# A change to a kernel

A Trainium2 kernel in raw Bass. Each change is traced through the code before it is run; then its result is given, and at the end why.

## The inputs

From the reference program:

~~~python
kernel_name = 'mk_conv_attn_hybrid_d2_conv_nhwc128_r4_824e5c'
~~~

The reference program's inputs, by name, type and shape:

~~~text
x: float32 [16, 16, 16, 32]
L0_conv_w_qkv: float32 [32, 384]
L0_conv_w_out: float32 [128, 32]
L0_conv_b_out: float32 [32]
L0_conv_g_ln: float32 [32]
L0_conv_b_ln: float32 [32]
L1_attn_Wq: float32 [32, 32]
L1_attn_Wk: float32 [32, 32]
L1_attn_Wv: float32 [32, 32]
L1_ffn_W: float32 [32, 32]
L1_ffn_V: float32 [32, 32]
L1_ffn_gamma: float32 [32]
L1_ffn_beta: float32 [32]
~~~

## The kernel

This version passes the check below. Parts that the changes do not touch are left out, as marked.

~~~python
from contextlib import ExitStack
import numpy as np
import concourse.bass as bass
from concourse import mybir
ALU = mybir.AluOpType
ACT = mybir.ActivationFunctionType
F32 = mybir.dt.float32
BF16 = mybir.dt.bfloat16
I32 = mybir.dt.int32
AX_X = mybir.AxisListType.X
P = 128
def conv_attn_rnn(nc, x, w_qkv, w_out, b_out, g_ln, b_ln, w_q, w_k, w_v, w_ffn, v_ffn, gamma, beta, out):
    B, HH, WW, C = x.shape
    T = HH * WW
    G = P // C
    R = B // G
    HALVES = T // P
    HEADS = w_out.shape[0] // C
    TW = HALVES * P
    TB = G * HALVES
    ATTN_SCALE = float(C) ** -0.5
    MASKED = -1e30
    EPS = 1e-5
    assert (P, G, R, HALVES, HEADS) == (128, 4, 4, 2, 4)
    STRIDE = 4
    CHUNKS = T // STRIDE
    WARM = 12
    LEAD = -(-WARM // STRIDE)
    STEPS = WARM + STRIDE
    CHAINS = 2
    RPC = R // CHAINS
    KEEP = {"inputs": 6, "input 1": 1, "input 2": 2, "value weights": 2,
            "queries 0": 2, "queries 1": 1, "keys 0": 2, "keys 1": 1,
            "projection 1": 3, "weights 0": 3, "turn 2": 3, "projection 2": 2,
            "second turns": 15, "second turn": 3, "batch statistics": 4, "scan": 9}
    AGREE = 2.0 ** -20
    with ExitStack() as ctx:
        def sb(name, shape, dt=F32):
            return ctx.enter_context(nc.sbuf_tensor(name, shape, dt))
        def sem(name):
            return ctx.enter_context(nc.semaphore(name))
        bank = [ctx.enter_context(nc.psum_tensor(f"bank{i}", [P, 512], F32)) for i in range(8)]
        x_tok = sb("x_tok", [P, HALVES, R, G, C])
        wqk4 = sb("wqk4", [P, 2 * P])
        wqk4_b = sb("wqk4_b", [P, 2 * P], BF16)
        wout_sb = sb("wout_sb", [P, C])
        wout_sum = sb("wout_sum", [P, 1])
        wout_c = sb("wout_c", [P, C])
        wout_bd = sb("wout_bd", [P, HEADS, C])
        wv_t = sb("wv_t", [P, 2, 2, C])
        proj = sb("proj", [P, HEADS, 2 * C + 2])
        brow = sb("brow", [P, C])
        bsum = sb("bsum", [P, 1])
        gln_bc = sb("gln_bc", [P, C])
        bln_bc = sb("bln_bc", [P, C])
        w_raw = sb("w_raw", [C, 3 * P + 5 * C + 2])
        small4 = sb("small4", [P, 5 * C + 2])
        gam4 = small4[:, 5 * C:5 * C + 1]
        bet4 = small4[:, 5 * C + 1:5 * C + 2]
        small_bd = sb("small_bd", [P, 5, G, C])
        wvT_bd = sb("wvT_bd", [P, P])
        wT_bd = sb("wT_bd", [P, P])
        vT_bd = sb("vT_bd", [P, P])
        score_bd = sb("score_bd", [P, P])
        table_in = sb("table_in", [P, 1])
        idle_b = sb("idle_b", [P, 512], BF16)
        ident = sb("ident", [P, P])
        ident_b = sb("ident_b", [P, P], BF16)
        rep_id = sb("rep_id", [C, G, C])
        negid_b = sb("negid_b", [P, P], BF16)
        blockmask = sb("blockmask", [P, HEADS, C])
        groupavg = sb("groupavg", [P, G, C])
        ones_f = sb("ones_f", [P, 1])
        halfneg = sb("halfneg", [P, 8])
        sel32 = sb("sel32", [P, 8, P], BF16)
        sel4 = sb("sel4", [P, G, P], BF16)
        sel8 = sb("sel8", [P, 8, P], BF16)
        mask_ts = sb("mask_ts", [P, P], BF16)
        mask_st = sb("mask_st", [P, P], BF16)
        gn_stats = sb("gn_stats", [P, R, 6])
        gn_mv = sb("gn_mv", [P, R, 2])
        gn_ve = sb("gn_ve", [P, R])
        gn_rs = sb("gn_rs", [P, R])
        xnT = sb("xnT", [P, R, TW])
        xnT_b = sb("xnT_b", [P, R, TW], BF16)
        xn1 = sb("xn1", [P, R, HALVES, G, 2 * C])
        xb = sb("xb", [P, R, G * HALVES, C])
        qmax_b = sb("qmax_b", [P, R, HALVES, G, HEADS], BF16)
        kmax_b = sb("kmax_b", [P, R, G], BF16)
        qshift = sb("qshift", [P, R, P], BF16)
        kshift = sb("kshift", [P, R, P], BF16)
        eqk = sb("eqk", [P, R, G, 512])
        gram = sb("gram", [P, R, 2, P])
        ksum_r = sb("ksum_r", [P, R, G])
        ctxn = sb("ctxn", [P, 2, G, C])
        ctxo = sb("ctxo", [P, R, G, P + HEADS])
        qsum_r = sb("qsum_r", [P, R, G, HALVES * HEADS])
        z4 = sb("z4", [P, R, G * HALVES, HEADS * C])
        z = sb("z", [P, R, G * HALVES, C])
        zg = sb("zg", [P, R, G * HALVES, C])
        sq = sb("sq", [P, 2, R, G * HALVES, C])
        ln_sum = sb("ln_sum", [P, 3, R, G * HALVES])
        ln_mean = sb("ln_mean", [P, 3, R, G * HALVES])
        ln_ve = sb("ln_ve", [P, 3, R, G * HALVES])
        ln_rs = sb("ln_rs", [P, 3, R, G * HALVES])
        ln_sd = sb("ln_sd", [P, R, G * HALVES])
        t1 = sb("t1", [P, R, G * HALVES, C])
        tc = sb("tc", [P, 2, R, G * HALVES, C])
        tn = sb("tn", [P, 2, R, HALVES, G, C])
        tnT = sb("tnT", [P, R, TW])
        tnT_b = sb("tnT_b", [P, R, TW], BF16)
        uT = sb("uT", [P, R, TW])
        uT_b = sb("uT_b", [P, R, TW], BF16)
        v1 = sb("v1", [P, R, HALVES, G, 2 * C])
        smax_b = sb("smax_b", [P, R, HALVES, G], BF16)
        sshift = sb("sshift", [P, R, P], BF16)
        probsT = eqk[:, :, :, 0:3 * P]
        pvT = z4[:].rearrange("p r k c -> p r (k c)")[:, :, 0:2 * TW].rearrange("p r (b t) -> p r b t", b=2)
        psum_r = sb("psum_r", [P, R, G * HALVES])
        attn = sb("attn", [P, R, G * HALVES, C])
        t2 = sb("t2", [P, R, G * HALVES, C])
        tn2T = sb("tn2T", [P, R, TW])
        wxT = sb("wxT", [P, R, TW])
        bn_stats = sb("bn_stats", [P, R, 6])
        bn_mv = sb("bn_mv", [P, 2])
        bn_sc = sb("bn_sc", [P, 8])
        wxn = sb("wxn", [P, STRIDE, R, CHUNKS])
        ys = sb("ys", [P, R, CHUNKS, STRIDE])
        warm = sb("warm", [P, WARM, R, CHUNKS])
        out_tok = sb("out_tok", [P, R, G, HALVES, C])
        diff = sb("diff", [P, R, CHUNKS - 1])
        worst = sb("worst", [P, 2])
        again = sb("again", [1, 1], I32)
        state = sb("state", [P, R, STRIDE])
        s_x = [sem(f"s_x{r}") for r in range(R)]
        s_wraw = sem("s_wraw")
        s_wsmall = sem("s_wsmall")
        s_rep = sem("s_rep")
        s_wqk4 = sem("s_wqk4")
        s_small4 = sem("s_small4")
        s_wout = sem("s_wout")
        s_lnp = sem("s_lnp")
        s_ident = sem("s_ident")
        s_idle = sem("s_idle")
        s_rows = sem("s_rows")
        s_const = sem("s_const")
        s_pool = sem("s_pool")
        s_dve = sem("s_dve")
        s_xT = sem("s_xT")
        s_gnve = sem("s_gnve")
        s_gnrs = sem("s_gnrs")
        s_xnT = sem("s_xnT")
        s_xnTb = sem("s_xnTb")
        s_xnk = sem("s_xnk")
        s_xn1 = sem("s_xn1")
        s_xb = sem("s_xb")
        s_wqkb = sem("s_wqkb")
        s_wprep = sem("s_wprep")
        s_wpe = sem("s_wpe")
        s_wev = sem("s_wev")
        s_maxA = sem("s_maxA")
        s_redA = sem("s_redA")
        s_negA = sem("s_negA")
        s_shA = sem("s_shA")
        s_qk = sem("s_qk")
        s_expA = sem("s_expA")
        s_gram = sem("s_gram")
        s_gramS = sem("s_gramS")
        s_ctx = sem("s_ctx")
        s_ctxS = sem("s_ctxS")
        s_out = sem("s_out")
        s_z4 = sem("s_z4")
        s_z = sem("s_z")
        s_t1 = sem("s_t1")
        s_sqin = [sem(f"s_sqin{n}") for n in range(3)]
        s_sq = [sem(f"s_sq{n}") for n in range(3)]
        s_ve = [sem(f"s_ve{n}") for n in range(3)]
        s_rs = [sem(f"s_rs{n}") for n in range(3)]
        s_sd = sem("s_sd")
        s_tn = [sem(f"s_tn{n}") for n in range(2)]
        s_T = sem("s_T")
        s_tnT = sem("s_tnT")
        s_tnTb = sem("s_tnTb")
        s_u = sem("s_u")
        s_uT = sem("s_uT")
        s_uTb = sem("s_uTb")
        s_v1 = sem("s_v1")
        s_maxB = sem("s_maxB")
        s_redB = sem("s_redB")
        s_negB = sem("s_negB")
        s_shB = sem("s_shB")
        s_st = sem("s_st")
        s_expB = sem("s_expB")
        s_pv = sem("s_pv")
        s_pvT = sem("s_pvT")
        s_pvk = sem("s_pvk")
        s_attn = sem("s_attn")
        s_T2 = sem("s_T2")
        s_tn2T = sem("s_tn2T")
        s_wx = sem("s_wx")
        s_wxS = sem("s_wxS")
        s_bnst = sem("s_bnst")
        s_bnin = sem("s_bnin")
        s_bnsc = sem("s_bnsc")
        s_bnp = sem("s_bnp")
        s_bnve = sem("s_bnve")
        s_bnrs = sem("s_bnrs")
        s_wxn = sem("s_wxn")
        s_pre = [sem(f"s_pre{c}") for c in range(CHAINS)]
        s_y = [sem(f"s_y{c}") for c in range(CHAINS)]
        s_yT = sem("s_yT")
        s_fin = sem("s_fin")
        s_stored = sem("s_stored")
        s_worst = sem("s_worst")
        s_votes = sem("s_votes")
        s_flag = sem("s_flag")
        s_mm = sem("s_mm")
        s_state = sem("s_state")
        s_kept = sem("s_kept")
        def place(s):
            at = (s - WARM) // STRIDE
            return (s - WARM) % STRIDE, at, max(0, -at)
        def step_by_step(engine):
            engine.wait_ge(s_flag, 1)
            return engine.If(engine.value_load(again[0:1, 0:1], min_val=0, max_val=P) > 0)
        xbank = [bank[4], bank[5], bank[6], bank[5]]
        assert R == 4
        tbank = [bank[4], bank[5], bank[5], bank[5]]
        vbank = [bank[7], bank[7], bank[7], bank[5]]
        wbank = [bank[4], bank[4], bank[4], bank[7]]
        def neg_banks(r):
            return (bank[7], bank[7]) if r == 0 else (bank[5], bank[5])
        block = ctx.enter_context(nc.Block())
        @block.sync
        def _(sp):
            def load(r):
                for h in range(HALVES):
                    sp.dma_start(x_tok[:, h, r],
                                 x.rearrange("b (h q) w c -> h (q w) b c", h=HALVES)[h, :, G * r:G * (r + 1)])\
                        .then_inc(s_x[r], 16)
# ... lines 241 to 251 left out
            for n, w in enumerate((gamma, beta)):
                at = 3 * P + 5 * C + n
                sp.dma_start(w_raw[:, at:at + 1], w.rearrange("(c a) -> c a", a=1)).then_inc(s_wsmall, 16)
            def store(time):
                for r in range(R):
                    sp.wait_ge(s_fin, time * R + r + 1)
                    sp.dma_start(out.rearrange("b (h q) w c -> (q w) (b h) c", h=HALVES)[:, TB * r:TB * (r + 1)],
                                 out_tok[:, r].rearrange("p g h c -> p (g h) c")).then_inc(s_stored, 16)
# ... lines 260 to 265 left out
        def _(pool):
            count = [0]
            def link(ins):
                count[0] += 1
                ins.then_inc(s_pool, 1)
                pool.wait_ge(s_pool, count[0])
            def select(t, op, fill, base, pattern, mult=1):
                return pool.affine_select(out=t, in_=t, compare_op=op, fill=fill, base=base,
                                          pattern=pattern, channel_multiplier=mult)
# ... lines 275 to 280 left out
            def gn(r):
                pool.wait_ge(s_gnve, r + 1)
                pool.tensor_tensor(gn_rs[:, r:r + 1], gn_ve[:, r:r + 1], halfneg[:, 0:1], ALU.pow).then_inc(s_gnrs, 1)
            def gn_cast(r):
                pool.wait_ge(s_xnT, r + 1)
                pool.tensor_copy(xnT_b[:, r], xnT[:, r]).then_inc(s_xnTb, 1)
# ... lines 287 to 314 left out
            def heads(r):
                pool.wait_ge(s_z4, G * (r + 1))
                link(pool.tensor_tensor(z4[:, r, :, 0:2 * C], z4[:, r, :, 0:2 * C], z4[:, r, :, 2 * C:4 * C], ALU.add))
                pool.tensor_tensor(z[:, r], z4[:, r, :, 0:C], z4[:, r, :, C:2 * C], ALU.add).then_inc(s_z, 1)
                pool.wait_ge(s_z, r + 1)
                link(pool.tensor_tensor(zg[:, r], z[:, r], gln_bc[:, None, :].broadcast_to([P, 8, C]), ALU.mult))
            def power(n, r):
                pool.wait_ge(s_ve[n], r + 1)
                pool.tensor_tensor(ln_rs[:, n, r], ln_ve[:, n, r], halfneg[:], ALU.pow).then_inc(s_rs[n], 1)
                if n == 0:
                    pool.wait_ge(s_rs[0], r + 1)
                    link(pool.tensor_tensor(zg[:, r], zg[:, r],
                                            ln_rs[:, 0, r][:, :, None].broadcast_to([P, G * HALVES, C]), ALU.mult))
                    pool.tensor_tensor(t1[:, r], zg[:, r], xb[:, r], ALU.add).then_inc(s_t1, 1)
# ... lines 329 to 351 left out
        def _(act):
            def evac(dst, src, ready, n, done):
                act.wait_ge(ready, n)
                act.copy(dst, src).then_inc(done, 1)
            evac(wqk4[:], bank[0][:, 0:2 * P], s_rep, 1, s_wqk4)
            def xn1_out(r):
                evac(xn1[:, r, :, :, 0:C], xbank[r][:, 0:256].rearrange("p (h g c) -> p h g c", h=2, g=G),
                     s_xnk, r + 1, s_xn1)
            def exp_a(r):
                for g in range(G):
                    act.wait_ge(s_qk, r * G + g + 1)
                    act.activation(eqk[:, r, g], bank[g][:], ACT.Exp).then_inc(s_expA, 1)
            def square(n, src, r):
                act.wait_ge(s_sqin[n], r + 1)
                act.activation(sq[:, n % 2, r], src[:, r], ACT.Square).then_inc(s_sq[n], 1)
            def square_z(r):
                act.wait_ge(s_z, r + 1)
                act.activation(sq[:, 0, r], z[:, r], ACT.Square).then_inc(s_sq[0], 1)
            def gram_out(r):
                evac(gram[:, r].rearrange("p b n -> p (b n)"), bank[4][:, 0:2 * P], s_gram, r + 1, s_gramS)
            def turned(r):
                evac(tnT[:, r], tbank[r][:, 0:TW], s_T, r + 1, s_tnT)
                evac(tnT_b[:, r], tbank[r][:, 0:TW], s_T, r + 1, s_tnTb)
            def projected(r):
                evac(uT_b[:, r], bank[6][:, 0:TW], s_u, r + 1, s_uTb)
                evac(uT[:, r], bank[6][:, 0:TW], s_u, r + 1, s_uT)
                evac(v1[:, r, :, :, 0:C], bank[6][:, 256:512].rearrange("p (h g c) -> p h g c", h=2, g=G),
                     s_u, r + 1, s_v1)
            def values_out(r):
                evac(pvT[:, r], vbank[r][:].rearrange("p (b t) -> p b t", b=2), s_pv, 2 * (r + 1), s_pvT)
            def exp_b(r):
                for g in range(G):
                    act.wait_ge(s_st, r * G + g + 1)
                    act.activation(probsT[:, r, g], bank[g][:, 0:3 * P], ACT.Exp).then_inc(s_expB, 1)
            def turned_2(r):
                evac(tn2T[:, r], wbank[r][:, 0:TW], s_T2, r + 1, s_tn2T)
            def ffn_out(r):
                if r == R - 1:
                    act.wait_ge(s_bnst, R)
                evac(wxT[:, r], wbank[r][:, 0:TW], s_wx, r + 1, s_wxS)
            def deviation(r):
                act.wait_ge(s_ve[2], r + 1)
                act.activation(ln_sd[:, r], ln_ve[:, 2, r], ACT.Sqrt).then_inc(s_sd, 1)
            def square_1(r):
                square(1, tc[:, 0], r)
            def square_2(r):
                square(2, tc[:, 1], r)
# ... lines 399 to 449 left out
            for s in range(STEPS):
                m, at, j0 = place(s)
                for c in range(CHAINS):
                    rr = slice(c * RPC, (c + 1) * RPC)
# ... lines 454 to 473 left out
        def _(dve):
            count = [0]
            def link(ins):
                count[0] += 1
                ins.then_inc(s_dve, 1)
                dve.wait_ge(s_dve, count[0])
# ... lines 480 to 491 left out
            def gn_stats_of(r):
                dve.wait_ge(s_xT, r + 1)
                link(dve.bn_stats(gn_stats[:, r], xbank[r][:, 0:TW]))
                link(dve.bn_aggr(gn_mv[:, r], gn_stats[:, r]))
                dve.tensor_scalar(gn_ve[:, r:r + 1], gn_mv[:, r, 1:2], EPS, None, ALU.add).then_inc(s_gnve, 1)
            def gn_apply(r):
                dve.wait_ge(s_gnrs, r + 1)
                dve.tensor_scalar(xnT[:, r], xbank[r][:, 0:TW], gn_mv[:, r, 0:1], gn_rs[:, r:r + 1],
                                  ALU.subtract, ALU.mult).then_inc(s_xnT, 1)
            def weights_1():
# ... lines 502 to 513 left out
                for a in range(2):
                    at = 2 * C * a + C
                    dve.tensor_scalar(proj[at:at + 1, 0, C * a:C * (a + 1)], brow[at:at + 1, :], bsum[at:at + 1, 0:1],
                                      None, ALU.subtract)
                    dve.memset(proj[at:at + 1, :, 2 * C + a:2 * C + a + 1], 1.0)
            def weights_2():
                dve.wait_ge(s_wpe, 1)
                dve.tensor_copy(wv_t[:, :, 0, :], bank[7][:, None, 0:C].broadcast_to([P, 2, C])).then_inc(s_wev, 1)
            def weights_3():
                dve.wait_ge(s_wpe, 2)
                for a in range(2):
                    ins = dve.tensor_copy(proj[2 * C * a:2 * C * a + C, :, C * a:C * (a + 1)],
                                          bank[7][2 * C * a:2 * C * a + C, 0:P].rearrange("p (e c) -> p e c", e=HEADS))
                ins.then_inc(s_wev, 1)
            def weights_4():
                dve.wait_ge(s_small4, 1)
                dve.tensor_tensor(small_bd[:], small4[:, 0:5 * C].rearrange("p (n c) -> p n c", n=5)[:, :, None, :]
                                  .broadcast_to([P, 5, G, C]), blockmask[:, None].broadcast_to([P, 5, G, C]),
                                  ALU.mult).then_inc(s_wprep, 1)
            def weights_5():
                dve.wait_ge(s_wpe, 3)
                dve.tensor_scalar(score_bd[:], bank[7][:, 0:P], ATTN_SCALE, None, ALU.mult)
                dve.tensor_copy(wvT_bd[:], bank[7][:, P:2 * P])
                dve.tensor_copy(wT_bd[:], bank[7][:, 2 * P:3 * P])
                dve.tensor_copy(vT_bd[:], bank[7][:, 3 * P:4 * P]).then_inc(s_wev, 1)
                dve.memset(v1[:, :, :, :, C + 1:], 0.0)
                dve.memset(v1[:, :, :, :, C:C + 1], 1.0)
                dve.memset(warm[:, :, :, 0:LEAD], 0.0).then_inc(s_rows, 1)
            def max_a(r):
                for g in range(G):
                    dve.wait_ge(s_maxA, r * G + g + 1)
                    dve.tensor_reduce(qmax_b[:, r, :, g, :],
                                      bank[g][:, 0:256].rearrange("p (h e d) -> p h e d", h=2, d=C), AX_X, ALU.max)
                    dve.tensor_reduce(kmax_b[:, r, g:g + 1], bank[g][:, 256:512], AX_X, ALU.max).then_inc(s_redA, 1)
            def shift_a(r):
                dve.wait_ge(s_negA, r + 1)
                dve.tensor_copy(qshift[0:32, r], neg_banks(r)[0][0:32, 384:])
                dve.tensor_copy(kshift[0:G, r], neg_banks(r)[1][0:G, 256:384]).then_inc(s_shA, 1)
            def contexts(r):
                m = bank[5][:, 0:2 * (2 * C + 2)].rearrange("p (b n) -> p b n", b=2)
                dve.wait_ge(s_ctx, r + 1)
                link(dve.reciprocal(ksum_r[:, r].rearrange("p (b a) -> p b a", b=2), m[:, :, 2 * C:2 * C + 2]))
                link(dve.tensor_tensor(ctxn[:, r % 2].rearrange("p (b a) c -> p b a c", b=2),
                                       m[:, :, 0:2 * C].rearrange("p b (a c) -> p b a c", a=2),
                                       ksum_r[:, r].rearrange("p (b a) -> p b a", b=2)[:, :, :, None]
                                       .broadcast_to([P, 2, 2, C]), ALU.mult))
                for b in range(2):
                    gs = slice(2 * b, 2 * b + 2)
                    dve.tensor_tensor(ctxo[:, r, gs, 0:P].rearrange("p g (e c) -> p g e c", e=HEADS),
                                      ctxn[:, r % 2, gs, None, :].broadcast_to([P, 2, HEADS, C]),
                                      blockmask[:, None].broadcast_to([P, 2, HEADS, C]), ALU.mult).then_inc(s_ctxS, 1)
            def heads(r, gs):
                for g in gs:
                    dve.wait_ge(s_out, r * G + g + 1)
                    o = bank[(7, 4)[g % 2]][:, 0:264].rearrange("p (h n) -> p h n", h=2)
                    rq = qsum_r[:, r, g].rearrange("p (h e) -> p h e", h=2)
                    link(dve.reciprocal(rq, o[:, :, P:P + HEADS]))
                    dve.tensor_tensor(z4[:, r].rearrange("p (h g) (e c) -> p g h e c", h=2, e=HEADS)[:, g],
                                      o[:, :, 0:P].rearrange("p h (e c) -> p h e c", e=HEADS),
                                      rq[:, :, :, None].broadcast_to([P, 2, HEADS, C]), ALU.mult).then_inc(s_z4, 1)
            def bc(t):
                return t[:, :, None].broadcast_to([P, G * HALVES, C])
            def variance(n, r):
                dve.wait_ge(s_sq[n], r + 1)
                link(dve.tensor_reduce(ln_sum[:, n, r], sq[:, n % 2, r], AX_X, ALU.add))
                dve.tensor_scalar(ln_ve[:, n, r], ln_sum[:, n, r], 1.0 / C, EPS, ALU.mult, ALU.add).then_inc(s_ve[n], 1)
            def center(n, src, r):
                link(dve.tensor_reduce(ln_mean[:, n, r], src[:, r], AX_X, ALU.add))
                link(dve.tensor_scalar(ln_mean[:, n, r], ln_mean[:, n, r], 1.0 / C, None, ALU.mult))
                dve.tensor_tensor(tc[:, n - 1, r], src[:, r], bc(ln_mean[:, n, r]), ALU.subtract).then_inc(s_sqin[n], 1)
            def normalize(n, r):
                if n == 2 and r >= 2:
                    dve.wait_ge(s_sd, r - 1)
                    link(dve.reciprocal(ln_rs[:, n, r], ln_sd[:, r]))
                else:
                    dve.wait_ge(s_rs[n], r + 1)
                dve.tensor_tensor(tn[:, n - 1, r].rearrange("p h g c -> p (h g) c"), tc[:, n - 1, r],
                                  bc(ln_rs[:, n, r]), ALU.mult).then_inc(s_tn[n - 1], 1)
            def gain(r):
                dve.wait_ge(s_t1, r + 1)
                center(1, t1, r)
            def max_b(r):
                for g in range(G):
                    dve.wait_ge(s_maxB, r * G + g + 1)
                    dve.tensor_reduce(smax_b[:, r, 0, g:g + 1], bank[g][:, 0:P], AX_X, ALU.max)
                    dve.tensor_reduce(smax_b[:, r, 1, g:g + 1], bank[g][:, P:3 * P], AX_X, ALU.max).then_inc(s_redB, 1)
            def shift_b(r):
                dve.wait_ge(s_negB, r + 1)
                dve.tensor_copy(sshift[0:8, r], bank[5][0:8, 0:P]).then_inc(s_shB, 1)
            def attend(r):
                dve.wait_ge(s_pvk, r + 1)
                pv = vbank[r][:].rearrange("p (k n) -> p k n", n=2 * C)
                link(dve.reciprocal(psum_r[:, r], pv[:, :, C]))
                dve.tensor_tensor(attn[:, r], pv[:, :, 0:C], bc(psum_r[:, r]), ALU.mult).then_inc(s_attn, 1)
            def add_attention(r):
                dve.wait_ge(s_attn, r + 1)
                link(dve.tensor_tensor(t2[:, r], attn[:, r], t1[:, r], ALU.add))
                center(2, t2, r)
            def wx_stats(r):
                dve.wait_ge(s_wx if r == R - 1 else s_wxS, r + 1)
                dve.bn_stats(bn_stats[:, r], wbank[r][:, 0:TW] if r == R - 1 else wxT[:, r]).then_inc(s_bnst, 1)
            gn_stats_of(0)
            dve.wait_ge(s_wqk4, 1)
            dve.tensor_copy(wqk4_b[:], wqk4[:]).then_inc(s_wqkb, 1)
            gn_apply(0)
            dve.wait_ge(s_xnT, 1)
            dve.tensor_copy(xnT_b[:, 0], xnT[:, 0]).then_inc(s_xnTb, 1)
            gn_stats_of(1)
            gn_apply(1)
            gn_stats_of(2)
            max_a(0)
            weights_2()
            gn_apply(2)
            shift_a(0)
            gn_stats_of(3)
            weights_1()
            gn_apply(3)
            weights_3()
            for r in range(R):
                if r == 3:
                    normalize(1, 0)
                if r >= 1:
                    contexts(r - 1)
                if r == 2:
                    variance(0, 0)
                if r + 1 < R:
                    max_a(r + 1)
                if r == 0:
                    weights_4()
                if r >= 1:
                    heads(r - 1, (0,))
                if r + 1 < R:
                    shift_a(r + 1)
                if r == 0:
                    weights_5()
                if r == 2:
                    gain(0)
                if r >= 1:
                    heads(r - 1, (1,))
                if r == 2:
                    variance(1, 0)
                if r == 3:
                    variance(0, 1)
                if r >= 1:
                    heads(r - 1, (2,))
                if r >= 1:
                    heads(r - 1, (3,))
            max_b(0)
            gain(1)
            shift_b(0)
            variance(1, 1)
            variance(0, 2)
            contexts(3)
            normalize(1, 1)
            heads(3, range(G))
            gain(2)
            max_b(1)
            variance(1, 2)
            shift_b(1)
            normalize(1, 2)
            variance(0, 3)
            gain(3)
            variance(1, 3)
            max_b(2)
            normalize(1, 3)
            attend(0)
            shift_b(2)
            add_attention(0)
            variance(2, 0)
            normalize(2, 0)
            max_b(3)
            attend(1)
            shift_b(3)
            add_attention(1)
            wx_stats(0)
            variance(2, 1)
            normalize(2, 1)
            attend(2)
            add_attention(2)
            attend(3)
            variance(2, 2)
            add_attention(3)
            normalize(2, 2)
            variance(2, 3)
            wx_stats(1)
            normalize(2, 3)
            wx_stats(2)
            wx_stats(3)
            dve.wait_ge(s_bnst, R)
            link(dve.bn_aggr(bn_mv[:], bn_stats[:].rearrange("p r n -> p (r n)")))
            dve.scalar_tensor_tensor(out=bn_mv[:, 1:2], in0=bn_mv[:, 0:1], scalar=bn_mv[:, 0:1], in1=bn_mv[:, 1:2],
                                     op0=ALU.mult, op1=ALU.add).then_inc(s_bnin, 1)
            dve.wait_ge(s_bnp, 1)
            dve.tensor_scalar(bn_sc[:, 2:3], bank[6][:, 0:1], -1.0, None, ALU.mult)
            link(dve.tensor_scalar(bn_sc[:, 3:4], bank[6][:, 1:2], EPS, None, ALU.add))
            dve.scalar_tensor_tensor(out=bn_sc[:, 0:1], in0=bank[6][:, 0:1], scalar=bn_sc[:, 2:3],
                                     in1=bn_sc[:, 3:4], op0=ALU.mult, op1=ALU.add).then_inc(s_bnve, 1)
            dve.wait_ge(s_bnrs, 1)
            link(dve.tensor_tensor(bn_sc[:, 4:5], bn_sc[:, 1:2], gam4, ALU.mult))
            dve.scalar_tensor_tensor(out=bn_sc[:, 6:7], in0=bn_sc[:, 4:5], scalar=bn_sc[:, 2:3], in1=bet4,
                                     op0=ALU.mult, op1=ALU.add).then_inc(s_bnsc, 1)
            dve.wait_ge(s_bnsc, 1)
            dve.wait_ge(s_wxS, R)
            for s in range(1, STRIDE + 1):
                m = place(s)[0]
                dve.tensor_scalar(wxn[:, m], wxT[:].rearrange("p r (j m) -> p m r j", m=STRIDE)[:, m],
                                  bn_sc[:, 4:5], bn_sc[:, 6:7], ALU.mult, ALU.add).then_inc(s_wxn, 1)
            def residual(time):
                for r in range(R):
                    dve.wait_ge(s_yT, time * R + r + 1)
                    dve.tensor_tensor(
                        out_tok[:, r].rearrange("p g h c -> p h g c"),
                        bank[4 + r][:, 0:TW].rearrange("p (h g c) -> p h g c", h=HALVES, g=G),
                        t2[:, r].rearrange("p (h g) c -> p h g c", h=HALVES), ALU.add).then_inc(s_fin, 1)
            dve.memset(state[:, :, STRIDE - 1:], 0.0).then_inc(s_state, 1)
            residual(0)
            link(dve.tensor_tensor(diff[:], warm[:, WARM - 1, :, 1:], ys[:, :, 0:CHUNKS - 1, STRIDE - 1], ALU.subtract))
            link(dve.tensor_tensor(diff[:], diff[:], diff[:], ALU.mult))
            link(dve.tensor_reduce(worst[:, 0:1], diff[:].rearrange("p r j -> p (r j)"), AX_X, ALU.max))
            dve.tensor_scalar(worst[:, 1:2], worst[:, 0:1], AGREE ** 2, None, ALU.is_gt).then_inc(s_worst, 1)
            dve.wait_ge(s_votes, 1)
            dve.tensor_copy(again[:], bank[0][0:1, 0:1]).then_inc(s_flag, 1)
            with step_by_step(dve):
                dve.wait_ge(s_stored, 16 * R)
                residual(1)
        @block.tensor
        def _(pe):
            def rows(t, g):
                return t[C * g:C * (g + 1)]
            def keep_awake(place_of_wait, at=7):
                for _ in range(KEEP[place_of_wait]):
                    pe.matmul(bank[at][:], idle_b[:, 0:P], idle_b[:], start=True, stop=True)
            rep = rep_id[:].rearrange("p g c -> p (g c)")
            def x_in(r):
                pe.wait_ge(s_x[r], 16 * HALVES)
                if r == 3:
                    pe.wait_ge(s_xn1, 2)
                for h in range(HALVES):
                    ins = pe.transpose(xbank[r][:, h * P:(h + 1) * P], x_tok[:, h, r].rearrange("p g c -> p (g c)"),
                                       ident[:])
                ins.then_inc(s_xT, 1)
            def x_back(r):
                pe.wait_ge(s_xnT, r + 1)
                for h in range(HALVES):
                    ins = pe.transpose(xbank[r][:, h * P:(h + 1) * P], xnT[:, r, h * P:(h + 1) * P], ident[:])
                ins.then_inc(s_xnk, 1)
            def value_weights():
                pe.transpose(bank[7][:, 0:C], w_raw[:, 2 * P:3 * P], ident[0:C, 0:C]).then_inc(s_wpe, 1)
            def projection():
                pe.wait_ge(s_wev, 1)
                pe.wait_ge(s_wprep, 1)
                pe.matmul(bank[7][:, 0:P], wv_t[:].rearrange("p a b c -> p (a b c)"), wout_bd[:].rearrange("p h c -> p (h c)"),
                          start=True, stop=True).then_inc(s_wpe, 1)
            def small_rows():
                pe.wait_ge(s_wsmall, 16 * 7)
                pe.wait_ge(s_wev, 2)
                pe.matmul(bank[7][:, 0:5 * C + 2], rep, w_raw[:, 3 * P:], start=True, stop=True).then_inc(s_rep, 1)
            def small_blocks():
                pe.wait_ge(s_wprep, 2)
                bd = [small_bd[:, n].rearrange("p g c -> p (g c)") for n in range(5)]
                pe.matmul(bank[7][:, 0:P], bd[0], bd[1], start=True, stop=True)
                for n in range(3):
                    ins = pe.transpose(bank[7][:, (n + 1) * P:(n + 2) * P], bd[2 + n], ident[:])
                ins.then_inc(s_wpe, 1)
            def max_a(r):
                if r == 0:
                    pe.wait_ge(s_wqkb, 1)
                pe.wait_ge(s_xnTb, r + 1)
                for h in range(HALVES):
                    for g in range(G):
                        if r and h == 0:
                            pe.wait_ge(s_expA, (r - 1) * G + g + 1)
                        pe.matmul(bank[g][:, h * P:(h + 1) * P], rows(xnT_b, g)[:, r, h * P:(h + 1) * P],
                                  rows(wqk4_b, g)[:, 0:P], start=True, stop=True)
                for g in range(G):
                    pe.matmul(bank[g][:, 256:512], rows(wqk4_b, g)[:, P:2 * P], rows(xnT_b, g)[:, r, :],
                              start=True, stop=True).then_inc(s_maxA, 1)
            def neg_a(r):
                if r == 0:
                    pe.wait_ge(s_wev, 1)
                if r == 1:
                    pe.wait_ge(s_xn1, R)
                pe.wait_ge(s_redA, G * (r + 1))
                pe.matmul(neg_banks(r)[0][0:32, 384:], qmax_b[:, r].rearrange("p h g e -> p (h g e)"), negid_b[:],
                          start=True, stop=True)
                pe.matmul(neg_banks(r)[1][0:G, 256:384], kmax_b[:, r], negid_b[:], start=True, stop=True).then_inc(s_negA, 1)
            def queries(r):
                for g in range(G):
                    if r == 0 and g % 2 == 0:
                        pe.wait_ge(s_xn1, 1)
                        keep_awake("queries 0", at=4)
                    if r == 1 and g % 2 == 0:
                        pe.wait_ge(s_xn1, 3)
                        keep_awake("queries 1", at=6)
                    pe.wait_ge(s_redA, r * G + g + 1)
                    pe.matmul(bank[g][:, 0:256], rows(wqk4, g)[:, 0:P], rows(xnT, g)[:, r, :],
                              start=True, stop=True)
            def keys(r, h):
                if r + h <= 1:
                    keep_awake(f"keys {r}", at=(4, 6)[r])
                for g in range(G):
                    pe.matmul(bank[g][:, 256 + h * P:256 + (h + 1) * P], rows(xnT, g)[:, r, h * P:(h + 1) * P],
                              rows(wqk4, g)[:, P:2 * P], start=False, stop=True, skip_group_check=True)
            def shifts_a(r):
                pe.wait_ge(s_shA, r + 1)
                if r == 0:
                    pe.wait_ge(s_const, 1)
                for g in range(G):
                    for h in range(HALVES):
                        pe.matmul(bank[g][:, h * P:(h + 1) * P], sel32[:, h * G + g, :], qshift[:, r],
                                  start=False, stop=True, skip_group_check=True)
                    for h in range(HALVES):
                        ins = pe.matmul(bank[g][:, 256 + h * P:256 + (h + 1) * P], sel4[:, g, :], kshift[:, r],
                                        start=False, stop=True, skip_group_check=True)
                    ins.then_inc(s_qk, 1)
            def grams(r):
                if r == 0:
                    pe.wait_ge(s_xn1, 1)
                if r == R - 1:
                    pe.wait_ge(s_z4, G * r)
                elif r >= 2:
                    pe.wait_ge(s_z4, G * (r - 1))
                for b in range(2):
                    for h in range(HALVES):
                        for a in range(2):
                            g = 2 * b + a
                            if h == 0:
                                pe.wait_ge(s_expA, r * G + g + 1)
                            ins = pe.matmul(bank[4][2 * C * a:2 * C * (a + 1), b * P:(b + 1) * P], xn1[:, r, h, g, :],
                                            eqk[:, r, g, 256 + h * P:256 + (h + 1) * P], start=(h == 0), stop=(h == 1))
                ins.then_inc(s_gram, 1)
            def contexts(r):
                pe.wait_ge(s_gramS, r + 1)
                if r == 0:
                    pe.wait_ge(s_wev, 2)
                n = 2 * C + 2
                for b in range(2):
                    for e in range(HEADS):
                        ins = pe.matmul(bank[5][C * e:C * (e + 1), n * b:n * (b + 1)], gram[:, r, b, C * e:C * (e + 1)],
                                        proj[:, e], start=True, stop=True)
                ins.then_inc(s_ctx, 1)
            def outs(r, gs):
                if r == 0 and gs and gs[0] == 0:
                    pe.wait_ge(s_wev, 3)
                for g in gs:
                    pe.wait_ge(s_ctxS, 2 * r + g // 2 + 1)
                    if r * G + g >= 2:
                        pe.wait_ge(s_z4, r * G + g - 1)
                    if g == 1 and r + 2 < R:
                        pe.wait_ge(s_gramS, r + 2)
                    for h in range(HALVES):
                        ins = pe.matmul(bank[(7, 4)[g % 2]][:, h * 132:(h + 1) * 132], eqk[:, r, g, h * P:(h + 1) * P],
                                        ctxo[:, r, g, :], start=True, stop=True)
                    ins.then_inc(s_out, 1)
            def turn(r):
                if r == 0:
                    pe.wait_ge(s_z4, 2 * G)
                elif r == 1:
                    pe.wait_ge(s_ctxS, 2 * R)
                if r:
                    pe.wait_ge(s_tnTb, r)
                    pe.wait_ge(s_shB, r)
                pe.wait_ge(s_tn[0], r + 1)
                for h in range(HALVES):
                    ins = pe.transpose(tbank[r][:, h * P:(h + 1) * P], tn[:, 0, r, h].rearrange("p g c -> p (g c)"),
                                       ident[:])
                ins.then_inc(s_T, 1)
            def project(r):
                if r:
                    pe.wait_ge(s_v1, r)
                else:
                    pe.wait_ge(s_ctxS, 6)
                pe.wait_ge(s_tnT, r + 1)
                pe.matmul(bank[6][:, 0:TW], score_bd[:], tnT[:, r], start=True, stop=True)
                for h in range(HALVES):
                    ins = pe.matmul(bank[6][:, 256 + h * P:256 + (h + 1) * P], tnT[:, r, h * P:(h + 1) * P],
                                    wvT_bd[:], start=True, stop=True)
                ins.then_inc(s_u, 1)
            def max_b(r):
                if r == 0:
                    pe.wait_ge(s_const, 3)
                pe.wait_ge(s_tnTb, r + 1)
                pe.wait_ge(s_uTb, r + 1)
                if r:
                    pe.wait_ge(s_expB, r * G)
                else:
                    pe.wait_ge(s_expA, R * G)
                for h in range(HALVES):
                    for g in range(G):
                        pe.matmul(bank[g][:, h * P:h * P + (h + 1) * P], rows(uT_b, g)[:, r, h * P:(h + 1) * P],
                                  rows(tnT_b, g)[:, r, 0:(h + 1) * P], start=(h == 0), stop=True,
                                  skip_group_check=(h == 1))
                for g in range(G):
                    for h in range(HALVES):
                        ins = pe.matmul(bank[g][:, 2 * h * P:(2 * h + 1) * P], ident_b[:], mask_ts[:],
                                        start=False, stop=True, skip_group_check=True)
                    ins.then_inc(s_maxB, 1)
            def neg_b(r):
                pe.wait_ge(s_redB, G * (r + 1))
                if r:
                    pe.wait_ge(s_tnTb, r + 1)
                pe.matmul(bank[5][0:8, 0:P], smax_b[:, r].rearrange("p h g -> p (h g)"), negid_b[:],
                          start=True, stop=True).then_inc(s_negB, 1)
            def scores(r, ks):
                if ks == 0:
                    pe.wait_ge(s_uT, r + 1)
                for g in range(G):
                    pe.wait_ge(s_redB, r * G + g + 1)
                    pe.matmul(bank[g][:, 256 * ks:256 * ks + TW - ks * P], rows(tnT, g)[:, r, ks * P:(ks + 1) * P],
                              rows(uT, g)[:, r, ks * P:TW], start=(ks == 0), stop=True,
                              skip_group_check=(ks == 1))
            def masks(r):
                for g in range(G):
                    for ks in range(HALVES):
                        pe.matmul(bank[g][:, 256 * ks:256 * ks + P], ident_b[:], mask_st[:],
                                  start=False, stop=True, skip_group_check=True)
            def shifts_b(r):
                pe.wait_ge(s_shB, r + 1)
                for g in range(G):
                    for ks in range(HALVES):
                        for qs in range(ks, HALVES):
                            at = 256 * ks + (qs - ks) * P
                            ins = pe.matmul(bank[g][:, at:at + P], sel8[:, qs * G + g, :], sshift[:, r],
                                            start=False, stop=True, skip_group_check=True)
                    ins.then_inc(s_st, 1)
            def values(r, b):
                if r == 0:
                    pe.wait_ge(s_z4, G * R)
                elif r < 3:
                    pe.wait_ge(s_attn, r)
                else:
                    pe.wait_ge(s_shB, R)
                pe.wait_ge(s_v1, r + 1)
                for g in (2 * b, 2 * b + 1):
                    pe.wait_ge(s_expB, r * G + g + 1)
                    for ks in range(HALVES):
                        ins = pe.matmul(vbank[r][64 * (g % 2):64 * (g % 2) + 64, b * TW + ks * P:(b + 1) * TW],
                                        v1[:, r, ks, g, :], probsT[:, r, g, 256 * ks:TW + ks * P],
                                        start=(ks == 0), stop=(ks == 1))
                ins.then_inc(s_pv, 1)
            def values_back(r):
                pe.wait_ge(s_pvT, r + 1)
                for h in range(HALVES):
                    for b in range(2):
                        ins = pe.transpose(vbank[r][:, (2 * h + b) * P:(2 * h + b + 1) * P],
                                           pvT[:, r, b, h * P:(h + 1) * P], ident[:])
                ins.then_inc(s_pvk, 1)
            def turn_2(r):
                pe.wait_ge(s_tn[1], r + 1)
                if r == 3:
                    pe.wait_ge(s_attn, 3)
                elif r:
                    pe.wait_ge(s_wxS, r)
                for h in range(HALVES):
                    ins = pe.transpose(wbank[r][:, h * P:(h + 1) * P], tn[:, 1, r, h].rearrange("p g c -> p (g c)"),
                                       ident[:])
                ins.then_inc(s_T2, 1)
            def ffn(r):
                pe.wait_ge(s_tn2T, r + 1)
                pe.matmul(wbank[r][:, 0:TW], wT_bd[:], tn2T[:, r], start=True, stop=True).then_inc(s_wx, 1)
            pe.wait_ge(s_idle, 1)
            keep_awake("inputs")
            pe.wait_ge(s_ident, 2)
            x_in(0)
            pe.wait_ge(s_wraw, 16)
            pe.matmul(bank[0][:, 0:2 * P], rep, w_raw[:, 0:2 * P], start=True, stop=True).then_inc(s_rep, 1)
            x_in(1)
            keep_awake("input 1")
            x_in(2)
            keep_awake("input 2")
            x_back(0)
            pe.wait_ge(s_wqk4, 1)
            max_a(0)
            x_back(1)
            keep_awake("value weights")
            value_weights()
            queries(0)
            neg_a(0)
            x_back(2)
            keys(0, 0)
            x_in(3)
            keys(0, 1)
            shifts_a(0)
            projection()
            for r in range(R):
                if r >= 1:
                    contexts(r - 1)
                if r + 1 < R:
                    max_a(r + 1)
                    if r == 0:
                        x_back(3)
                        small_rows()
                    grams(r)
                    outs(r - 1, (0,) if r else ())
                    queries(r + 1)
                    neg_a(r + 1)
                    outs(r - 1, (1,) if r else ())
                    keys(r + 1, 0)
                    outs(r - 1, (2,) if r else ())
                    if r == 0:
                        small_blocks()
                    keys(r + 1, 1)
                    outs(r - 1, (3,) if r else ())
                    shifts_a(r + 1)
                else:
                    turn(0)
                    outs(r - 1, (0,))
                    pe.wait_ge(s_tnTb, 1)
                    outs(r - 1, (1,))
                    project(0)
                    outs(r - 1, (2, 3))
                    max_b(0)
                    grams(r)
            scores(0, 0)
            neg_b(0)
            scores(0, 1)
            pe.wait_ge(s_v1, 1)
            pe.wait_ge(s_shB, 1)
            contexts(3)
            masks(0)
            shifts_b(0)
            outs(3, (0, 1))
            for r in range(R):
                if r == 0:
                    turn(1)
                    outs(3, (2, 3))
                else:
                    values(r - 1, 0)
                if r == 0:
                    pe.wait_ge(s_v1, 1)
                    keep_awake("projection 1", at=6)
                if r == 1:
                    keep_awake("projection 2", at=4)
                if r + 1 < R:
                    project(r + 1)
                if r == 0:
                    pe.wait_ge(s_expB, G)
                    keep_awake("weights 0", at=3)
                if r >= 1:
                    values(r - 1, 1)
                if r + 1 < R:
                    max_b(r + 1)
                if r == 2:
                    turn_2(0)
                if r == 3:
                    values(3, 0)
                if r >= 1:
                    values_back(r - 1)
                if r == 2:
                    ffn(0)
                if r + 1 < R:
                    scores(r + 1, 0)
                    neg_b(r + 1)
                    scores(r + 1, 1)
                    if r == 0:
                        pe.wait_ge(s_z4, G * R)
                        keep_awake("turn 2", at=7)
                    if r + 2 < R:
                        turn(r + 2)
                    masks(r + 1)
                    shifts_b(r + 1)
            values(3, 1)
            turn_2(1)
            values_back(3)
            ffn(1)
            keep_awake("second turns", at=3)
            for r in range(2, R):
                turn_2(r)
                keep_awake("second turn", at=3)
                ffn(r)
            keep_awake("batch statistics", at=3)
            pe.wait_ge(s_bnin, 1)
            pe.matmul(bank[6][:, 0:2], groupavg[:].rearrange("p g c -> p (g c)"), bn_mv[:],
                      start=True, stop=True).then_inc(s_bnp, 1)
            keep_awake("scan", at=3)
            def part(c, s):
                return bank[2 * c + s % 2][:, 0:RPC * CHUNKS].rearrange("p (r j) -> p r j", r=RPC)
            def inputs(c, s):
                m, at, j0 = place(s)
                if s >= 3:
                    pe.wait_ge(s_y[c], s - 1)
                if s <= STRIDE:
                    pe.wait_ge(s_wxn, s)
                pe.matmul(part(c, s)[:, :, j0:], ident[:], wxn[:, m, c * RPC:(c + 1) * RPC, j0 + at:CHUNKS + at],
                          start=True, stop=False)
            for c in range(CHAINS):
                inputs(c, 1)
            for s in range(1, STEPS):
                j0 = place(s)[2]
                for c in range(CHAINS):
                    rr = slice(c * RPC, (c + 1) * RPC)
                    src = warm[:, s - 1, rr, j0:] if s <= WARM else ys[:, rr, :, s - 1 - WARM]
                    pe.wait_ge(s_y[c], s)
                    pe.matmul(part(c, s)[:, :, j0:], vT_bd[:], src, start=False, stop=True).then_inc(s_pre[c], 1)
                    if s + 1 < STEPS:
                        inputs(c, s + 1)
            def back(time):
                for r in range(R):
                    if time:
                        pe.wait_ge(s_fin, R)
                    else:
                        pe.wait_ge(s_y[r // RPC], STEPS)
                    for h in range(HALVES):
                        js = slice(h * CHUNKS // 2, (h + 1) * CHUNKS // 2)
                        ins = pe.transpose(bank[4 + r][:, h * P:(h + 1) * P],
                                           ys[:, r, js].rearrange("p j m -> p (j m)"), ident[:])
                    ins.then_inc(s_yT, 1)
            back(0)
            pe.wait_ge(s_worst, 1)
            pe.matmul(bank[0][0:1, 0:1], worst[:, 1:2], ones_f[:], start=True, stop=True).then_inc(s_votes, 1)
            with step_by_step(pe):
                with pe.Fori(0, CHUNKS) as j:
                    for m in range(STRIDE):
                        pe.matmul(bank[m % 4][:, 0:R], ident[:], wxn[:, m, :, bass.ds(j, 1)], start=True, stop=False)
                        pe.wait_ge(s_state, j * STRIDE + (m + 1))
                        pe.matmul(bank[m % 4][:, 0:R], vT_bd[:], state[:, :, (m + STRIDE - 1) % STRIDE],
                                  start=False, stop=True).then_inc(s_mm, 1)
                pe.wait_ge(s_kept, CHUNKS + 1)
                back(1)
_INS = ["x", "L0_conv_w_qkv", "L0_conv_w_out", "L0_conv_b_out", "L0_conv_g_ln", "L0_conv_b_ln", "L1_attn_Wq",
        "L1_attn_Wk", "L1_attn_Wv", "L1_ffn_W", "L1_ffn_V", "L1_ffn_gamma", "L1_ffn_beta"]
def kernel(**inputs):
    import concourse.bacc as _bacc
    from concourse.bass_utils import run_bass_kernel_spmd as _run
    nc = _bacc.Bacc("TRN2", target_bir_lowering=False, num_devices=1)
    arrays, args = {}, []
    for name in _INS:
        a = np.ascontiguousarray(inputs[name])
        arrays[f"in_{name}_dram"] = a
        args.append(nc.dram_tensor(f"in_{name}_dram", a.shape, mybir.dt.from_np(a.dtype), kind="ExternalInput").ap())
    shape = np.asarray(inputs["x"]).shape
    args.append(nc.dram_tensor("out_0_dram", shape, F32, kind="ExternalOutput").ap())
    conv_attn_rnn(nc, *args)
    r = _run(nc, [arrays], core_ids=[0])
    return r.results[0]["out_0_dram"]
~~~

## The check

Each version is built for the chip and then run in the instruction-level simulator with its race detector on. The run must end, and the outputs must be finite and agree with the reference within bounds. A version can fail by a data race, a semaphore race, a deadlock, NaN or inf, wrong values, a read of memory that it has not written, or a refusal by the build. The simulator fills memory that was never written with NaN and refuses most reads of bytes that still belong to an earlier tile.

## Change 1, to the kernel above

~~~diff
--- before.py
+++ after.py
@@ -30,8 +30,8 @@
     CHAINS = 2
     RPC = R // CHAINS
     KEEP = {"inputs": 6, "input 1": 1, "input 2": 2, "value weights": 2,
-            "queries 0": 2, "queries 1": 1, "keys 0": 2, "keys 1": 1,
-            "projection 1": 3, "weights 0": 3, "turn 2": 3, "projection 2": 2,
+            "queries 0": 2, "queries 1": 1, "keys 0": 2, "keys 1": 1, "queries": 2, "causal": 4, "scores 0": 3, "scores": 3,
+            "projection 1": 3, "weights 0": 3, "turn 2": 6, "projection 2": 2,
             "second turns": 15, "second turn": 3, "batch statistics": 4, "scan": 9}
     AGREE = 2.0 ** -20
     with ExitStack() as ctx:
@@ -805,6 +805,8 @@
                     if r == 1 and g % 2 == 0:
                         pe.wait_ge(s_xn1, 3)
                         keep_awake("queries 1", at=6)
+                    if r >= 2 and (g == 2 or r == 3 and g == 0):
+                        keep_awake("queries", at=6)
                     pe.wait_ge(s_redA, r * G + g + 1)
                     pe.matmul(bank[g][:, 0:256], rows(wqk4, g)[:, 0:P], rows(xnT, g)[:, r, :],
                               start=True, stop=True)
@@ -1017,6 +1019,7 @@
                     shifts_a(r + 1)
                 else:
                     turn(0)
+                    keep_awake("causal", at=6)
                     outs(r - 1, (0,))
                     pe.wait_ge(s_tnTb, 1)
                     outs(r - 1, (1,))
@@ -1028,6 +1031,7 @@
             neg_b(0)
             scores(0, 1)
             pe.wait_ge(s_v1, 1)
+            keep_awake("scores 0", at=6)
             pe.wait_ge(s_shB, 1)
             contexts(3)
             masks(0)
@@ -1061,6 +1065,10 @@
                     values_back(r - 1)
                 if r == 2:
                     ffn(0)
+                if r < 2:
+                    if r == 0:
+                        pe.wait_ge(s_z4, G * R)
+                    keep_awake("scores", at=4)
                 if r + 1 < R:
                     scores(r + 1, 0)
                     neg_b(r + 1)
~~~

### Trace

1. The diff, hunk by hunk.
 - `KEEP`: new keys "queries" 2, "causal" 4, "scores 0" 3, "scores" 3; "turn 2" goes from 3 to 6 (bank 7).
 - `queries(r)`: for r=2 at g=2, and r=3 at g=0 and g=2, two idle matmuls into bank 6.
 - Main loop, r=3: four idle matmuls into bank 6 after `turn(0)`.
 - After `pe.wait_ge(s_v1, 1)`: three into bank 6.
 - Last loop: r=0 waits `s_z4 >= G * R` = 16, then three into bank 4; r=1 puts three into bank 4 with no wait.

2. Operands. `pe.matmul(bank[at][:], idle_b[:, 0:P], idle_b[:], start=True, stop=True)` writes 512 fp32 columns, exactly one bank, from bf16 SBUF. `idle_b` is guarded by `pe.wait_ge(s_idle, 1)` ahead of the first idle matmul. All four literal keys exist in `KEEP`. Every call overwrites the whole bank and, as the Trainium skill's PSUM page states, `start` clears the written bits over the bank. The bank must therefore hold no live data, no open group and no pending reader.

3. `queries`, bank 6. Does anything still read it at r=2? Its earlier tenant is `xbank[2]`: transpose in, `gn_stats_of(2)`, `gn_apply(2)`, `x_back(2)`, then `xn1_out(2)` on the scalar engine. `x_back(2)` waits `s_xnT >= 3`, which follows the DVE reads. `queries(1)` waits `s_xn1 >= 3` before its own bank-6 filler, and `neg_a(1)` waits `s_xn1 >= R` = 4. Both precede `queries(2)` on PE. The next tenant, `project(0)`, comes later in PE order. The groups open during `queries` are in banks 0 to 3, so bank 6's cleared bits do not reach them. Bank 6 is empty for r=2 and r=3 alike.

4. "causal", bank 6, between `turn(0)` and `outs(2, (0,))`. `project(0)` is still three calls away, and `projected(0)` reads only after `s_u >= 1`, incremented by that project. PSUM writes land in issue order on TensorE, so the filler is overwritten by `start=True` writes to columns 0 to 511 before any read. `turn(0)` itself uses bank 4, untouched here.

5. "scores 0", bank 6, while `project(0)` results may be live. Three readers: `uT_b`, `uT`, `v1`. `max_b(0)` waited `s_uTb >= 1`, `scores(0, 0)` waited `s_uT >= 1`, and the line before the filler waits `s_v1 >= 1`. Each reader has its own wait. `project(1)` rewrites the bank later.

6. "scores" at r=0, bank 4. Tenants in order: `xbank[0]` (`s_xn1` reached 4), grams 0 to 3, odd-g outs, and `tbank[0]`. `turn(0)` has readers `tnT` and `tnT_b`: `project(0)` waited `s_tnT >= 1`, and `outs(2, (1,))` was preceded by `s_tnTb >= 1`. `grams(3)` is read by `gram_out(3)`; `contexts(3)` waited `s_gramS >= 4`. Then `outs(3, (0, 1))` and `outs(3, (2, 3))` use bank 4 for g=1 and g=3; the last DVE read increments `s_z4` to 4*4 = 16, the value waited for.

7. Could this earlier wait deadlock? `heads(3, range(G))` needs `s_out` 13 to 16, whose last matmuls come from `outs(3, (2, 3))`, already issued earlier in the r=0 trip. On DVE, `heads(3)` precedes `max_b(1)`. The following `scores(1, 0)` waits `s_redB >= 5`, which only `max_b(1)` supplies, so PE already had to sit until `heads(3)` had been passed by DVE. The new wait asks for nothing that lies behind later PE work. The scalar order in lines 399 to 449 is left out, but it need not supply anything later for this wait than for that one.

8. "scores" at r=1, bank 4, no wait. Since r=0 PE has put only "projection 2" filler there. `turn(1)` to `turn(3)` use bank 5, `values` 0 to 2 bank 7, `project` bank 6. `turn_2(0)`, the next tenant, comes at r=2, where `r < 2` is false; its transposes overwrite the columns that `turned_2(0)` reads.

9. "turn 2" now six, bank 7. The `s_z4 >= 16` wait still stands in front; outs for g=2 are read, and `values(0, 0)` starts afterwards at r=1. Only the count grows.

10. Forecast: no fault stands. The riskiest access is the bank-4 filler at r=0, over the last heads output; `pe.wait_ge(s_z4, G * R)` orders it. The left-out scalar schedule is the remaining uncertainty. A pass is expected.

Verdict before the run: it passes the check (chance of passing: 95 in 100).

### Result

The version passed the check. It also gave the right result on a Trainium2 chip.

## Why change 1 passed

A near version failed with a data race:

~~~text
PsumBankConflict: PSUM bank conflict (core 0): PE WRITE(bank4) and the earlier DVE READ(bank4) both use PSUM bank 4, partitions 0-31, and nothing orders them: the earlier instruction is DVE instruction #168 and engine PE is only synchronized with DVE instructions through #164.
Prior Instruction I-871 : DVE TensorTensor wait:S[s_dve]>=47 out=[dt.float32@z4_set+3456:[[4096, 128], [512, 2], [1, 128]]] in=[dt.float32@bank4_set:[[512, 128], [132, 2], [1, 128]], dt.float32@qsum_r_set+120:[[128, 128], [1, 8], [0, 32]]] op=AluOpType.mult  update:S[s_z4]++1
[cut]
~~~

From that version to this one:

~~~diff
--- before.py
+++ after.py
@@ -1067,4 +1067,6 @@
                     ffn(0)
                 if r < 2:
+                    if r == 0:
+                        pe.wait_ge(s_z4, G * R)
                     keep_awake("scores", at=4)
                 if r + 1 < R:
~~~

The easiest place to break was the idle write to bank 4 in the r=0 trip of the last loop. `outs(3, (2, 3))` has just filled bank 4 for g=3, and DVE `heads(3, range(G))` must still read it. Before the filler, PE's strongest earlier wait on this is the one in `outs`: `pe.wait_ge(s_z4, r * G + g - 1)`, which is 14 for r=3, g=3. That covers the g=1 read only. The version at hand adds `pe.wait_ge(s_z4, G * R)`, which is 16, the value after the g=3 multiply.

The near version lacks just that wait. Its message names a DVE multiply writing `z4_set+3456`, which is 3*1024 + 3*128, and reading `qsum_r_set+120`, which is 3*32 + 3*8: r=3, g=3. PE was synchronized only through #164. With two DVE instructions per g, #168 minus four is the g=1 multiply, matching 14. The message as printed does not name the PE instruction by call, but it can only be the "scores" filler: that is the only PE write to bank 4 between `outs(3, (2, 3))` and the `pe.wait_ge(s_z4, G * R)` that stands before the "turn 2" filler.

The deciding rule comes from the message and the Trainium skill's PSUM page: two engines may not touch one bank in the same quadrant unordered. No new deadlock arises, since `scores(1, 0)` already needs `max_b(1)`, which DVE runs after `heads(3)`. The chip run gave the right result.

The trace in hindsight. The forecast was right. Step 6 decided it: it named the last DVE read of bank 4 and the matching value 16. One step has false words. Step 6 says "Tenants in order: `xbank[0]` (`s_xn1` reached 4), grams 0 to 3, odd-g outs, and `tbank[0]`"; in PE order `turn(0)`, the writer of `tbank[0]`, comes before `grams(3)` and the g=1 and g=3 outs of r=2 and r=3. Its closing waits are still correct. The result settles step 7's deadlock doubt, which rested partly on the left-out scalar schedule, for the simulator and for the chip run.

To carry over. To add an idle matmul to a PSUM bank, find the bank's last reader on another engine and check that a PE wait covers that read itself; a producer-side wait two groups behind, such as 14 where 16 is needed, does not cover it.
